# A change to a kernel

A Trainium2 kernel in raw Bass. Each change is traced through the code before it is run; then its result is given, and at the end why.

## The inputs

From the reference program:

~~~python
kernel_name = 'mk_vit_tower_d1_tok_img4096_r4_4be77d'
~~~

The reference program's inputs, by name, type and shape:

~~~text
x: float32 [64, 64, 64, 2]
L0_tok_A_abslog: float32 [64, 64]
L0_tok_A_phase: float32 [64, 64]
L0_attn_Wqkv: float32 [1024, 1088]
L0_attn_Wo: float32 [1024, 1024]
L0_ffn_A_w: float32 [512, 1024]
L0_ffn_B_w: float32 [1024, 512]
L0_ffn_Wq_w: float32 [16, 1024]
L0_ffn_keys: float32 [64, 16]
~~~

## The kernel

This version passes the check below. Parts that the changes do not touch are left out, as marked.

~~~python
import math
from contextlib import ExitStack
import numpy as np
import concourse.bass as bass
from concourse import mybir
F32 = mybir.dt.float32
F16 = mybir.dt.float16
I32 = mybir.dt.int32
ALU = mybir.AluOpType
ACT = mybir.ActivationFunctionType
AX = mybir.AxisListType.X
RMAX = bass.bass_isa.ReduceOp.max
P = 128
BATCH, SEQ, HID = 64, 64, 1024
MODES = 64
HEADS, DH = 32, 32
NE, RANK, TOPK, RDIM = 64, 8, 16, 16
BOT = NE * RANK
KT = HID // P
ZT = BOT // P
WO_PARTS = 4
TILES = BATCH * SEQ // P
EPS = 1e-5
SOFT_SCALE = DH ** -0.5
FFN_SCALE = 32 / TOPK
HALF = 512
NQ, NA, NB = 4, 16, 16
TK = NA + NB + NQ
HC = 4
CHUNKS = SEQ // HC
A_COLS, Q_COLS, B_COLS = slice(0, NA), slice(NA, NA + NQ), slice(NA + NQ, TK)
ROUND = 12582912.0
ROUND_13 = 1536.0
TWO_PI_HI = 6.28125
TWO_PI_LO = 2 * math.pi - TWO_PI_HI
TURN = 6.283185
TAKEN = -3.0e38
FIRST, LAST = -1, TILES + 1
STEADY = (3, TILES - 2)
def has(part, i):
    lo, hi = {"next": (-1, TILES - 2), "attn": (0, TILES - 1), "proj": (1, TILES), "ffn": (2, TILES + 1)}[part]
    return lo <= i <= hi
BANKS = {
    "turn": [("x2_0", "ffn"), ("x2_1", "ffn"), ("qT_0", "attn"), ("qT_1", "attn"),
             ("zT", "ffn"), ("x1_0", "next"), ("x1_1", "next")],
    "wide0": [("q_0", "attn"), ("z", "ffn"), ("f_1", "ffn"), ("o_1", "proj")],
    "wide1": [("q_1", "attn"), ("f_0", "ffn"), ("o_0", "proj")],
    "small": [("kv", "attn"), ("kT", "attn"), ("r", "ffn")],
    "sc0": [("s_0", "attn"), ("p_0", "attn"), ("a_0", "attn")],
    "sc1": [("s_1", "attn"), ("p_1", "attn"), ("a_1", "attn")],
    "sc2": [("s_2", "attn"), ("p_2", "attn")],
    "sc3": [("s_3", "attn"), ("p_3", "attn")],
}
BANK_OF = {user: bank for bank, users in BANKS.items() for user, _ in users}
def uses_before(user, i):
    users = BANKS[BANK_OF[user]]
    at = [u for u, _ in users].index(user)
    if not isinstance(i, int):
        return (i - STEADY[0]) * len(users) + uses_before(user, STEADY[0])
    return (sum(has(part, j) for j in range(FIRST, i) for _, part in users)
            + sum(has(part, i) for _, part in users[:at]))
def wait(eng, sem, value):
    if isinstance(value, int) and value <= 0:
        return
    eng.wait_ge(sem, value)
def steps(eng, body):
    for i in range(FIRST, STEADY[0]):
        body(i, lambda part, i=i: has(part, i))
    with eng.Fori(STEADY[0], STEADY[1]) as i:
        body(i, lambda part: True)
    for i in range(STEADY[1], LAST + 1):
        body(i, lambda part, i=i: has(part, i))
def vit_layer(nc, x, abslog, phase, wqkv, wo, aw, bw, wq, keys,
              ident_c, alibi_c, times_c, out):
    ctx = ExitStack()
    with ctx:
        def sb(name, shape, dt=F32):
            return ctx.enter_context(nc.sbuf_tensor(name, shape, dt))
        def sem(name):
            return ctx.enter_context(nc.semaphore(name))
        h_dram = nc.dram_tensor("h_rows", [BATCH * SEQ, HID], F32, kind="Internal").ap()
        QKV = HID + 2 * DH
        wqkv_s = sb("wqkv_s", [P, 2, KT, QKV], F16)
        wa_s = sb("wa_s", [P, 2, KT, BOT], F16)
        wr_s = sb("wr_s", [P, 2, KT, NE], F16)
        wb_s = sb("wb_s", [P, 2, ZT, HID], F16)
        wo_s = sb("wo_s", [P, 2, KT, HID], F16)
        stage = sb("stage", [P, KT * QKV])
        stage_a = wb_s[:, :, :, :].rearrange("p s k n -> p (s k n)").bitcast(F32)
        ident = sb("ident", [P, P])
        scales = sb("scales", [P, 5, 8])
        consts = sb("consts", [P, 8])
        keys_s = sb("keys_s", [P, RDIM])
        keysT_s = sb("keysT_s", [RDIM, NE])
        wq_s = sb("wq_s", [RDIM, HID])
        RW, QW, AW, OW, BW = range(5)
        ARENA = 17600
        arena = sb("arena", [P, ARENA])
        top = [0]
        def take(cols, dt=F32, rows=P):
            at = top[0]
            n = cols if dt == F32 else (cols + 1) // 2
            top[0] += n
            assert top[0] <= ARENA, top[0]
            v = arena[0:rows, at:at + n]
            return v if dt == F32 else v.bitcast(dt)
        al_s, ph_s = take(MODES, rows=SEQ), take(MODES, rows=SEQ)
        xin = [take(HC * 2 * MODES, rows=BATCH) for _ in range(2)]
# ... lines 109 to 112 left out
        quarter = take(2)
        vtab = [take(SEQ * TK).rearrange("p (h k) -> p h k", k=TK) for _ in range(2)]
        gtab = [take(SEQ * NQ).rearrange("p (h q) -> p h q", q=NQ) for _ in range(2)]
        RW_ = NA * NB
        DW_ = NQ * BATCH
        at_parts = top[0]
        r_full, d_full = ([take(HC * RW_) for _ in range(2)] for _ in range(2))
        r_term, d_term = take(HC * RW_), take(HC * DW_)
        krow = [take(HC * HALF) for _ in range(2)]
        top[0] = at_parts
        turn, turn_abs, etab = (take(SEQ * TK).rearrange("p (h k) -> p h k", k=TK) for _ in range(3))
        top[0] = 0
        h_in = take(HID)
        h_res = take(HID)
        h_mid = take(HID)
        h_out = take(HID)
        xn1, xn2 = h_in, take(HID)
        x1T = take(2 * HID, F16).rearrange("p (s k t) -> p s k t", s=2, k=KT)
        x2T = take(2 * HID, F16).rearrange("p (s k t) -> p s k t", s=2, k=KT)
        attT = take(2 * HID, F16).rearrange("p (s k t) -> p s k t", s=2, k=KT)
        zT = take(2 * BOT, F16).rearrange("p (s k t) -> p s k t", s=2, k=ZT)
        q_then_p = take(HEADS * SEQ)
        q_row = q_then_p[:, 0:HID]
        qT = q_then_p[:, HID:2 * HID].bitcast(F16).rearrange("p (s g t) -> p s g t", s=2, g=KT)
        pT = q_then_p.rearrange("p (u t) -> p u t", t=P)
        k_rep = take(4 * DH)
        k_blk = take(2 * 2 * 4 * SEQ, F16).rearrange("p (s b j k) -> p s b j k", s=2, b=2, j=4)
        v_blk = take(2 * 2 * DH).rearrange("p (b m) -> p b m", b=2)
        probs = take(HEADS * SEQ)
        alibi = take(HEADS * SEQ)
        smax, ssum, srec = take(HEADS), take(HEADS), take(HEADS)
# ... lines 144 to 151 left out
        ps = ctx.enter_context(nc.psum_tensor("ps", [P, 8, HALF], F32))
# ... lines 153 to 155 left out
        passed = sem("passed")
        const_in = sem("const_in")
        tab_in = sem("tab_in")
        x_in = [sem(f"x_in{n}") for n in range(2)]
# ... lines 160 to 192 left out
        blocks_zero = sem("blocks_zero")
        alibi_in = sem("alibi_in")
        h_loaded = sem("h_loaded")
        hres_loaded = sem("hres_loaded")
        out_stored = sem("out_stored")
        stats1, stats2 = sem("stats1"), sem("stats2")
        mv_ready = [sem("mean_var1"), sem("mean_var2")]
        rsd = [sem("rstd_steps1"), sem("rstd_steps2")]
        xn1_ready, xn2_ready = sem("xn1_ready"), sem("xn2_ready")
        hi_done = sem("hi_done")
        keys_copied = sem("keys_copied")
        keys_hi = sem("keys_hi")
        max_ready = sem("max_ready")
        shifted = sem("shifted")
        exps_done = sem("exps_done")
        sums = sem("sums")
        probs_ready = sem("probs_ready")
        route = sem("route")
        route_exp = sem("route_exp")
        PREPS = [(AW, g, 0) for g in range(KT)] + [(BW, g, part) for g in range(ZT) for part in range(HID // HALF)]
        def ffn_weight(w):
            if w == AW:
                return stage_a.rearrange("p (m k) -> p m k", m=ZT), wa_s
            return stage[:, 0:ZT * HID].rearrange("p (m k) -> p m k", m=KT), wb_s
        HI = [("x2_0", "ffn"), ("x2_1", "ffn"), ("qT_0", "attn"), ("qT_1", "attn"), ("zT", "ffn"), ("x1_0", "next"), ("x1_1", "next"),
              ("a_0", "attn"), ("a_1", "attn")]
        def hi_after(user, i):
            at = [u for u, _ in HI].index(user)
            if not isinstance(i, int):
                return (i - STEADY[0]) * len(HI) + hi_after(user, STEADY[0])
            return (sum(has(part, j) for j in range(FIRST, i) for _, part in HI)
                    + sum(has(part, i) for _, part in HI[:at + 1]))
        def filled(eng, user, i):
            wait(eng, full[BANK_OF[user]], uses_before(user, i) + 1)
        def emptied(eng, user, i):
            wait(eng, free[BANK_OF[user]], uses_before(user, i) + 1)
        def take_bank(eng, user, i):
            wait(eng, free[BANK_OF[user]], uses_before(user, i))
        def phase1_over(eng):
            eng.wait_ge(krow_ready, SEQ)
            for b in range(2):
                eng.wait_ge(k_stored[b], 64 * CHUNKS // 2)
        def apart(eng):
            eng.sem_inc(passed)
        block = ctx.enter_context(nc.Block())
        @block.sync
        def _(sp):
            for dst, src in ((ident[:, :], ident_c), (al_s, abslog), (ph_s, phase)):
                sp.dma_start(dst, src).then_inc(const_in, 16)
            sp.dma_start(times, times_c).then_inc(tab_in, 16)
            sp.dma_start(keys_s[0:NE, :], keys).then_inc(const_in, 16)
            sp.dma_start(wq_s[:, :], wq).then_inc(const_in, 16)
            x_v = x.rearrange("c h n t -> c (h n t)")
            def load_x(n, buf):
                w = HC * 2 * MODES
                sp.dma_start(xin[buf], x_v[:, bass.ds(n * w, w)]).then_inc(x_in[buf], 16)
            load_x(0, 0)
            load_x(1, 1)
            sp.dma_start(stage[:, :].rearrange("p (k n) -> p k n", k=KT),
                         wqkv.rearrange("(k p) n -> p k n", p=P)).then_inc(wqkv_in, 16)
            sp.dma_start(stage_a.rearrange("p (m k) -> p m k", m=ZT),
                         aw.rearrange("(m p) k -> p m k", p=P)).then_inc(a_in, 16)
            def next_x(n, b):
                wait(sp, xT_ready, n + 1)
                load_x(n + 2, b)
            k_v = h_dram.rearrange("(c h) (qh ql r) -> ql c h qh r", h=SEQ, ql=2, r=RW_)
            def store_k(n, b):
                wait(sp, krow_ready, HC * (n + 1))
                src = krow[b].rearrange("p (h q r) -> p h q r", h=HC, q=2)
                for ql in range(2):
                    for qh in range(2):
                        sp.dma_start(k_v[ql, :, bass.ds(n * HC, HC), qh, :],
                                     src[ql * BATCH:(ql + 1) * BATCH, :, qh, :]).then_inc(k_stored[b], 16)
            next_x(0, 0)
            for n in range(1, 6):
                next_x(n, n % 2)
                store_k(n - 1, (n - 1) % 2)
            with sp.Fori(3, 3 + KT // 2) as j:
                for b in range(2):
                    n = 2 * j + b
                    next_x(n, b)
                    store_k(n - 1, 1 - b)
                    wait(sp, wqkv_lo, n - 5)
                    sp.dma_start(stage[:, bass.ds((n - 6) * HID, HID)],
                                 wo[bass.ds((n - 6) * P, P), :]).then_inc(wo_in, 16)
            for n in range(6 + KT, CHUNKS):
                store_k(n - 1, (n - 1) % 2)
            store_k(CHUNKS - 1, 1)
            phase1_over(sp)
            def load(dst, tile, done):
                sp.dma_start(dst, h_dram[bass.ds(tile * P, P), :]).then_inc(done, 16)
            load(h_in, 0, h_loaded)
            sp.dma_start(alibi, alibi_c).then_inc(alibi_in, 16)
            def step(i, on):
                if isinstance(i, int) and i == 0:
                    sp.wait_ge(wo_lo, WO_PARTS // 2)
                    sp.dma_start(stage[:, 0:ZT * HID].rearrange("p (m k) -> p m k", m=KT),
                                 bw.rearrange("(m p) k -> p m k", p=P)).then_inc(b_in, 16)
                if on("next"):
                    if not isinstance(i, int) or i + 2 < TILES:
                        filled(sp, "x1_1", i)
                        load(h_in, i + 2, h_loaded)
                if on("ffn"):
                    emptied(sp, "f_0", i)
                    apart(sp)
                    emptied(sp, "f_1", i)
                    sp.dma_start(out[bass.ds((i - 2) * P, P), :], h_out).then_inc(out_stored, 16)
                if on("attn"):
                    if on("proj"):
                        emptied(sp, "o_0", i)
                        apart(sp)
                        emptied(sp, "o_1", i)
                    load(h_res, i, hres_loaded)
            steps(sp, step)
            sp.wait_ge(out_stored, 16 * TILES)
        @block.tensor
        def _(pe):
            eye = ident[:, :]
            pe.wait_ge(const_in, 16 * 5)
            for src, at in ((al_s, 0), (ph_s, 1)):
                for half in range(2):
                    mm = pe.matmul(ps[half * 64:half * 64 + 64, at, 0:SEQ], src, ident[0:SEQ, 0:SEQ],
                                   start=True, stop=True)
            mm.then_inc(poles_T, 1)
            pe.matmul(ps[0:RDIM, 2, 0:NE], keys_s[0:NE, :], ident[0:NE, 0:NE],
                      start=True, stop=True).then_inc(keys_T, 1)
            pe.wait_ge(keys_Ts, 1)
# ... lines 320 to 324 left out
            def chunk_turn(n, j, b):
                pe.wait_ge(x_in[b], 16 * (j + 1))
                wait(pe, d_parts_ready, n - 1)
                apart(pe)
                v = xin[b].rearrange("c (h n t) -> c h t n", h=HC, t=2)
                for t in range(2):
                    for h in range(HC):
                        for half in range(2):
                            mm = pe.matmul(ps[half * 64:half * 64 + 64, b, (t * HC + h) * 64:(t * HC + h + 1) * 64],
                                           v[:, h, t, :], ident[0:BATCH, 0:BATCH], start=True, stop=True)
                mm.then_inc(xT_ready, 1)
            def chunk_contract(n, b):
                wait(pe, r_ready, n + 1)
                wait(pe, d_ready, n + 1)
                for h in range(HC):
                    wait(pe, krow_ready, HC * (n - 1) + h + 1)
                    for q in range(2):
                        mm = pe.matmul(ps[:, 4 + h, q * RW_:(q + 1) * RW_],
                                       d_full[b][:, h * DW_ + q * P:h * DW_ + (q + 1) * P],
                                       r_full[b][:, h * RW_:(h + 1) * RW_], start=True, stop=True)
                    mm.then_inc(k_ready, 1)
# ... lines 346 to 358 left out
            def prepare(n):
                w, g, part = PREPS[n]
                src, _ = ffn_weight(w)
                if n in (0, KT):
                    pe.wait_ge(wscale, w + 1)
                if KT <= n < KT + 4:
                    take_bank(pe, f"s_{n % 4}", 1)
                wait(pe, prep_free, n - 3)
                for m in range(4):
                    mm = pe.transpose(bank[f"sc{n % 4}"][:, m * P:(m + 1) * P],
                                      src[:, 4 * part + m, g * P:(g + 1) * P], eye)
                mm.then_inc(prep_full, 1)
# ... lines 371 to 373 left out
            PASSES = ((0, 0), (0, 1), (1, 0))
            def product(dst, xt, w, ktiles, cols):
                return product_part(dst, xt, w, ktiles, cols, 0, ktiles)
            def product_part(dst, xt, w, ktiles, cols, k0, k1):
                for k in range(k0, k1):
                    for n, (s, ws) in enumerate(PASSES):
                        mm = pe.matmul(dst, xt[:, s, k, :], w[:, ws, k, cols],
                                       start=(k == 0 and n == 0), stop=(k == ktiles - 1 and n == 2))
                return mm
            def fill(user, i, mm):
                mm.then_inc(full[BANK_OF[user]], 1)
            def turn(user, i, src, k0, nk):
                take_bank(pe, user, i)
                for k in range(nk):
                    mm = pe.transpose(bank[BANK_OF[user]][:, k * P:(k + 1) * P],
                                      src[:, (k0 + k) * P:(k0 + k + 1) * P], eye)
                fill(user, i, mm)
            def step(i, on):
                if isinstance(i, int) and i == 0:
                    pe.wait_ge(wqkv_lo, KT)
                    pe.wait_ge(router_lo, 1)
                    pe.wait_ge(blocks_zero, 1)
                preparing = isinstance(i, int) and i == 1
                if on("attn"):
                    emptied(pe, "x1_1", i - 1)
                    take_bank(pe, "kv", i)
                    fill("kv", i, product(bank["small"][:, 0:2 * DH], x1T, wqkv_s, KT, slice(HID, QKV)))
                if on("attn"):
                    take_bank(pe, "q_0", i)
                    for k in range(KT):
                        mm = product_part(bank["wide0"], x1T, wqkv_s, KT, slice(0, HALF), k, k + 1)
                        if k == KT - 1:
                            fill("q_0", i, mm)
                        if preparing and k % 2:
                            prepare(KT + k // 2)
                    wait(pe, keys_copied, i + 1)
                    turn("kT", i, k_rep, 0, 1)
                if on("ffn"):
                    wait(pe, xn2_ready, i - 1)
                    turn("x2_0", i, xn2, 0, 4)
                if on("attn"):
                    take_bank(pe, "q_1", i)
                    product_part(bank["wide1"], x1T, wqkv_s, KT, slice(HALF, HID), 0, 4)
                    if preparing:
                        for n in (4, 5):
                            prepare(KT + n)
                if on("ffn"):
                    turn("x2_1", i, xn2, 4, 4)
                if on("attn"):
                    fill("q_1", i, product_part(bank["wide1"], x1T, wqkv_s, KT, slice(HALF, HID), 4, KT))
                if preparing:
                    for n in (6, 7):
                        prepare(KT + n)
                    pe.wait_ge(prep_free, len(PREPS))
                if on("ffn"):
                    emptied(pe, "x2_1", i)
                    take_bank(pe, "r", i)
                    fill("r", i, product(bank["small"][:, 0:NE], x2T, wr_s, KT, slice(0, NE)))
                    take_bank(pe, "z", i)
                    product_part(bank["wide0"], x2T, wa_s, KT, slice(0, BOT), 0, 2)
                if on("attn"):
                    emptied(pe, "q_0", i)
                    turn("qT_0", i, q_row, 0, 4)
                if on("ffn"):
                    product_part(bank["wide0"], x2T, wa_s, KT, slice(0, BOT), 2, 6)
                if on("attn"):
                    emptied(pe, "q_1", i)
                    turn("qT_1", i, q_row, 4, 4)
                if on("ffn"):
                    fill("z", i, product_part(bank["wide0"], x2T, wa_s, KT, slice(0, BOT), 6, KT))
                def scores(n):
                    take_bank(pe, f"s_{n}", i)
                    emptied(pe, f"qT_{n // 2}", i)
                    if n == 0:
                        emptied(pe, "kT", i)
                    for g in range(2):
                        for b in range(2):
# ... lines 451 to 456 left out
                if on("attn"):
                    scores(0)
                    scores(1)
                if on("ffn"):
                    emptied(pe, "z", i)
                    turn("zT", i, zg, 0, ZT)
                if on("attn"):
                    scores(2)
                    scores(3)
                if on("ffn"):
                    emptied(pe, "zT", i)
                    take_bank(pe, "f_0", i)
                    product_part(bank["wide1"], zT, wb_s, ZT, slice(0, HALF), 0, 2)
                if on("next"):
                    wait(pe, xn1_ready, i + 2)
                    turn("x1_0", i, xn1, 0, 4)
                if on("ffn"):
                    fill("f_0", i, product_part(bank["wide1"], zT, wb_s, ZT, slice(0, HALF), 2, ZT))
                    take_bank(pe, "f_1", i)
                    product_part(bank["wide0"], zT, wb_s, ZT, slice(HALF, HID), 0, 2)
                if on("next"):
                    turn("x1_1", i, xn1, 4, 4)
                if on("ffn"):
                    fill("f_1", i, product_part(bank["wide0"], zT, wb_s, ZT, slice(HALF, HID), 2, ZT))
                if on("proj"):
                    if isinstance(i, int) and i == 1:
                        pe.wait_ge(wo_lo, WO_PARTS)
                    emptied(pe, "a_1", i - 1)
                    take_bank(pe, "o_0", i)
                    fill("o_0", i, product(bank["wide1"], attT, wo_s, KT, slice(0, HALF)))
                    take_bank(pe, "o_1", i)
                    fill("o_1", i, product(bank["wide0"], attT, wo_s, KT, slice(HALF, HID)))
                if on("attn"):
# ... lines 490 to 496 left out
                    for u in range(4):
                        emptied(pe, f"p_{u}", i)
                        if u == 0:
                            emptied(pe, "kv", i)
                        att = bank[f"sc{u // 2}"].rearrange("p (c b t) -> p c b t", c=4, b=2)
                        for b in range(2):
# ... lines 503 to 510 left out
        def _(act):
            cp = ACT.Copy
            act.wait_ge(keys_T, 1)
            act.activation(keysT_s[:, :], ps[0:RDIM, 2, 0:NE], cp).then_inc(keys_Ts, 1)
            act.wait_ge(exponent_ready, 1)
            act.activation(etab, etab, ACT.Exp).then_inc(exp_done, 1)
# ... lines 517 to 532 left out
            def chunk(n, j, b):
                if not isinstance(j, int) or j > 0:
                    act.wait_ge(k_stored[b], 64 * j)
                for h in range(HC):
                    wait(act, k_ready, HC * n + h + 1)
                    act.activation(krow[b][:, h * HALF:(h + 1) * HALF], ps[:, 4 + h, :], cp).then_inc(krow_ready, 1)
            for b in range(2):
                chunk(b, 0, b)
# ... lines 541 to 550 left out
            def prepare(n):
                w, g, part = PREPS[n]
                act.wait_ge(prep_full, n + 1)
                act.activation(ffn_weight(w)[1][:, 0, g, part * HALF:(part + 1) * HALF], bank[f"sc{n % 4}"], cp,
                               scale=scales[:, w, 4:5]).then_inc(prep_hi, 1)
            def split_wo(m):
                n = KT // WO_PARTS
                act.activation(wo_s[:, 0, m * n:(m + 1) * n, :],
                               stage[:, m * n * HID:(m + 1) * n * HID].rearrange("p (k n) -> p k n", n=HID), cp,
                               scale=scales[:, OW, 4:5]).then_inc(wo_hi, 1)
            act.wait_ge(wscale, AW + 1)
            for n in range(KT):
                prepare(n)
            phase1_over(act)
            def hi(user, i, dst):
                filled(act, user, i)
                act.activation(dst, bank[BANK_OF[user]], cp).then_inc(hi_done, 1)
            def evac(user, i, dst):
                filled(act, user, i)
                act.activation(dst, bank[BANK_OF[user]], cp).then_inc(free[BANK_OF[user]], 1)
            def halves(t, k0, nk):
                return t[:, 0, k0:k0 + nk, :].rearrange("p k t -> p (k t)")
            def step(i, on):
                preparing = isinstance(i, int) and i == 1
                if on("attn"):
                    filled(act, "kv", i)
                    act.activation(k_rep.rearrange("p (j d) -> p j d", j=4),
                                   bank["small"][:, 0:DH].unsqueeze(1).broadcast_to([P, 4, DH]),
                                   cp).then_inc(keys_copied, 1)
                    for b in range(2):
                        for m in range(2):
                            ins = act.activation(v_blk[m * 64:(m + 1) * 64, b, m * DH:(m + 1) * DH],
                                                 bank["small"][b * 64:(b + 1) * 64, DH:2 * DH], cp)
                    ins.then_inc(free["small"], 1)
                    if preparing:
                        for n in range(4):
                            prepare(KT + n)
                    if isinstance(i, int) and i == 0:
                        act.wait_ge(wscale, OW + 1)
                        split_wo(0)
                    evac("q_0", i, q_row[:, 0:HALF])
                    filled(act, "kT", i)
                    for j in range(4):
                        rows = slice(j * 32, j * 32 + 32)
                        ins = act.activation(k_blk[rows, 0, :, j, :],
                                             bank["small"][rows, 0:P].rearrange("p (b k) -> p b k", b=2), cp)
                    ins.then_inc(keys_hi, 1)
                    if isinstance(i, int) and i == 0:
                        split_wo(1)
                if on("ffn"):
                    hi("x2_0", i, halves(x2T, 0, 4))
                    hi("x2_1", i, halves(x2T, 4, 4))
                if on("attn"):
                    if preparing:
                        for n in range(4, 8):
                            prepare(KT + n)
                    evac("q_1", i, q_row[:, HALF:HID])
                    hi("qT_0", i, halves(qT, 0, 4))
                if on("ffn"):
                    wait(act, route, 8 * (i - 2) + 6)
                    act.activation(r_exp, r_exp, ACT.Exp).then_inc(route_exp, 1)
                if on("attn"):
                    hi("qT_1", i, halves(qT, 4, 4))
                    if isinstance(i, int) and i == 0:
                        split_wo(2)
                if on("ffn"):
                    filled(act, "zT", i)
                    act.activation(halves(zT, 0, ZT), bank["turn"], cp).then_inc(hi_done, 1)
                if on("next"):
                    hi("x1_0", i, halves(x1T, 0, 4))
                    hi("x1_1", i, halves(x1T, 4, 4))
                if on("attn"):
                    for n in range(2):
                        wait(act, shifted, 2 * i + n + 1)
                        v = probs[:, n * 1024:(n + 1) * 1024]
                        act.activation(v, v, ACT.Exp).then_inc(exps_done, 1)
                    if isinstance(i, int) and i == 0:
                        split_wo(3)
                    for u in range(4):
                        evac(f"p_{u}", i, pT[:, 4 * u:4 * u + 4, :].rearrange("p u t -> p (u t)"))
                    for u in range(2):
                        hi(f"a_{u}", i, halves(attT, 4 * u, 4))
            steps(act, step)
        @block.gpsimd
        def _(pool):
            def link(ins, n):
                ins.then_inc(pool_steps, 1)
                pool.wait_ge(pool_steps, n)
# ... lines 639 to 645 left out
            def scale_of_all(w):
                pool.wait_ge(wmax, w + 1)
                pool.partition_all_reduce(scales[:, w, 1:2], scales[:, w, 0:1], P, RMAX).then_inc(wmax_all, 1)
# ... lines 649 to 666 left out
            def chunk(n, b):
                wait(pool, r_parts_ready, n + 1)
                pool.tensor_tensor(r_full[b], r_full[b], r_term, ALU.add).then_inc(r_ready, 1)
                wait(pool, d_parts_ready, n + 1)
                pool.tensor_tensor(d_full[b], d_full[b], d_term, ALU.add).then_inc(d_ready, 1)
# ... lines 672 to 699 left out
            def step(i, on):
                if on("next"):
                    rstd(0, i + 1)
                if isinstance(i, int) and i == -1:
                    scale_of_all(OW)
                if on("proj"):
                    rstd(1, i - 1)
                if isinstance(i, int) and i == 0:
                    scale_of_all(BW)
            steps(pool, step)
        @block.vector
        def _(dve):
            cnt = [0]
            def link(ins):
                cnt[0] += 1
                ins.then_inc(dve_steps, 1)
                dve.wait_ge(dve_steps, cnt[0])
            def wrap(dst, src, n_):
                link(dve.tensor_scalar(n_, src, 1 / (2 * math.pi), ROUND, ALU.mult, ALU.add))
                link(dve.tensor_scalar(n_, n_, ROUND, None, ALU.subtract))
                link(dve.scalar_tensor_tensor(dst, n_, -TWO_PI_HI, src, ALU.mult, ALU.add))
                link(dve.scalar_tensor_tensor(dst, n_, -TWO_PI_LO, dst, ALU.mult, ALU.add))
# ... lines 722 to 746 left out
            link(dve.tensor_scalar(turn_abs, turn, ROUND, ROUND, ALU.add, ALU.subtract))
            dve.tensor_tensor(turn, turn, turn_abs, ALU.subtract).then_inc(turn_ready, 1)
            dve.wait_ge(turn_ready, 1)
            dve.tensor_scalar(turn_abs.bitcast(I32), turn.bitcast(I32), 0x7FFFFFFF, None,
                              ALU.bitwise_and).then_inc(turn_ready, 1)
            def weight_max(w, view):
                dve.tensor_reduce(scales[:, w, 0:1], view, AX, ALU.max, apply_absolute_value=True).then_inc(wmax, 1)
            def weight_scale(w):
                dve.wait_ge(wmax_all, w + 1)
                link(dve.tensor_scalar(scales[:, w, 1:2], scales[:, w, 1:2], 1e-30, None, ALU.max))
                link(dve.tensor_scalar(scales[:, w, 2:3].bitcast(I32), scales[:, w, 1:2].bitcast(I32),
                                       0x7F800000, None, ALU.bitwise_and))
                link(dve.reciprocal(scales[:, w, 3:4], scales[:, w, 2:3]))
                link(dve.tensor_scalar(scales[:, w, 5:6], scales[:, w, 2:3], 0.125, None, ALU.mult))
                dve.tensor_scalar(scales[:, w, 4:5], scales[:, w, 3:4], 8.0, None, ALU.mult).then_inc(wscale, 1)
                dve.wait_ge(wscale, w + 1)
# ... lines 763 to 784 left out
            dve.tensor_tensor(gtab[0], gtab[0], tmp[0], ALU.add).then_inc(tabs_ready, 1)
            dve.tensor_tensor(gtab[1], gtab[1], tmp[1], ALU.subtract).then_inc(tabs_ready, 1)
            dve.wait_ge(tabs_ready, 2)
            dve.wait_ge(router_hi, 1)
            dve.scalar_tensor_tensor(wr_s[:, 1, :, :].rearrange("p k e -> p (k e)"), ps[:, 3, :], scales[:, RW, 4:5],
                                     wr_s[:, 0, :, :].rearrange("p k e -> p (k e)"),
                                     ALU.mult, ALU.subtract).then_inc(router_lo, 1)
            def chunk(n, b):
                hs = bass.ds(n * HC, HC)
                def r_product(dst, v):
                    alpha = vtab[v][:, hs, A_COLS].unsqueeze(3).broadcast_to([P, HC, NA, NB])
                    beta = vtab[v][:, hs, B_COLS].unsqueeze(2).broadcast_to([P, HC, NA, NB])
                    return dve.tensor_tensor(dst.rearrange("p (h a b) -> p h a b", h=HC, a=NA), alpha, beta, ALU.mult)
                def d_product(dst, v):
                    xs = ps[:, b, v * HC * 64:(v + 1) * HC * 64].rearrange("p (h c) -> p h c", h=HC)
                    return dve.tensor_tensor(dst.rearrange("p (h q c) -> p h q c", h=HC, q=NQ),
                                             xs.unsqueeze(2).broadcast_to([P, HC, NQ, BATCH]),
                                             gtab[v][:, hs, :].unsqueeze(3).broadcast_to([P, HC, NQ, BATCH]), ALU.mult)
# ... lines 803 to 818 left out
            with dve.Fori(2, 2 + KT // 2) as j:
                for b in range(2):
# ... lines 821 to 823 left out
                    dve.scalar_tensor_tensor(
                        wqkv_s[:, 1, k, :], stage[:, :].rearrange("p (k n) -> p k n", k=KT)[:, k, :],
                        scales[:, QW, 4:5], wqkv_s[:, 0, k, :], ALU.mult, ALU.subtract).then_inc(wqkv_lo, 1)
            with dve.Fori(2 + KT // 2, CHUNKS // 2) as j:
                for b in range(2):
# ... lines 829 to 837 left out
            def prepare(n):
                w, g, part = PREPS[n]
                cols, dst = slice(part * HALF, (part + 1) * HALF), ffn_weight(w)[1]
                dve.wait_ge(prep_hi, n + 1)
                dve.scalar_tensor_tensor(dst[:, 1, g, cols], bank[f"sc{n % 4}"], scales[:, w, 4:5],
                                         dst[:, 0, g, cols], ALU.mult, ALU.subtract).then_inc(prep_free, 1)
            for n in range(KT):
                prepare(n)
            link(dve.scalar_tensor_tensor(c_score, inv[QW], SOFT_SCALE, inv[QW], ALU.mult, ALU.mult))
            phase1_over(dve)
            def lo(user, i, t, k0, nk):
                wait(dve, hi_done, hi_after(user, i))
                dve.tensor_tensor(t[:, 1, k0:k0 + nk, :].rearrange("p k t -> p (k t)"), bank[BANK_OF[user]],
                                  t[:, 0, k0:k0 + nk, :].rearrange("p k t -> p (k t)"),
                                  ALU.subtract).then_inc(free[BANK_OF[user]], 1)
            def norm_stats(l, src, n):
                for k in range(2):
                    dve.bn_stats(bn[:, l, 6 * k:6 * k + 6], src[:, k * HALF:(k + 1) * HALF]).then_inc(stats1, 1)
                wait(dve, stats1, 2 * (n + 1))
                apart(dve)
                dve.bn_aggr(mv[:, l, :], bn[:, l, :]).then_inc(mv_ready[l], 1)
            def normalise(l, src, dst, n, done):
                wait(dve, rsd[l], 6 * (n + 1))
                dve.tensor_scalar(dst, src, mv[:, l, 0:1], rs[:, l, 5:6], ALU.subtract, ALU.mult).then_inc(done, 1)
            def split_wo(m):
                n = KT // WO_PARTS
                cols = slice(m * n * HID, (m + 1) * n * HID)
                dve.wait_ge(wo_hi, m + 1)
                dve.scalar_tensor_tensor(wo_s[:, 1, m * n:(m + 1) * n, :].rearrange("p k n -> p (k n)"),
                                         stage[:, cols], scales[:, OW, 4:5],
                                         wo_s[:, 0, m * n:(m + 1) * n, :].rearrange("p k n -> p (k n)"),
                                         ALU.mult, ALU.subtract).then_inc(wo_lo, 1)
            def step(i, on):
                if on("next"):
                    wait(dve, h_loaded, 16 * (i + 2))
                    norm_stats(0, h_in, i + 1)
                if on("attn"):
                    wait(dve, keys_hi, i + 1)
                    for j in range(4):
                        rows = slice(j * 32, j * 32 + 32)
                        ins = dve.tensor_tensor(k_blk[rows, 1, :, j, :],
                                                bank["small"][rows, 0:P].rearrange("p (b k) -> p b k", b=2),
                                                k_blk[rows, 0, :, j, :], ALU.subtract)
                    ins.then_inc(free["small"], 1)
                if on("ffn"):
                    lo("x2_0", i, x2T, 0, 4)
                    lo("x2_1", i, x2T, 4, 4)
                if on("next"):
                    normalise(0, h_in, xn1, i + 1, xn1_ready)
                if isinstance(i, int) and i == 0:
                    split_wo(0)
                if isinstance(i, int) and i == 1:
                    for n in range(KT, len(PREPS)):
                        prepare(n)
                if on("ffn"):
                    t = i - 2
                    filled(dve, "r", i)
                    base = 8 * t
                    dve.tensor_scalar(r_sc, bank["small"][:, 0:NE], inv[RW], None, ALU.mult).then_inc(free["small"], 1)
                    emptied(dve, "r", i)
                    apart(dve)
                    dve.max(m8a, r_sc).then_inc(route, 1)
                    wait(dve, route, base + 1)
                    apart(dve)
                    dve.match_replace(r_w1, m8a, r_sc, TAKEN).then_inc(route, 1)
                    wait(dve, route, base + 2)
                    apart(dve)
                    dve.max(m8b, r_w1).then_inc(route, 1)
                    wait(dve, route, base + 3)
                    apart(dve)
                    dve.match_replace(r_w2, m8b, r_w1, TAKEN).then_inc(route, 1)
                    wait(dve, route, base + 4)
                    dve.tensor_scalar(r_sel, r_w2, TAKEN, None, ALU.is_equal).then_inc(route, 1)
                    dve.tensor_scalar(r_exp, r_sc, m8a[:, 0:1], None, ALU.subtract).then_inc(route, 1)
                    wait(dve, route_exp, t + 1)
                    dve.scalar_tensor_tensor(r_gate, r_exp, 1.0, r_sel, ALU.mult, ALU.mult,
# ... lines 914 to 928 left out
                def biased(n):
                    filled(dve, f"s_{n}", i)
                    cols = slice(n * HALF, (n + 1) * HALF)
                    dve.scalar_tensor_tensor(probs[:, cols], bank[f"sc{n}"], c_score, alibi[:, cols],
                                             ALU.mult, ALU.add).then_inc(free[f"sc{n}"], 1)
                p3 = probs.rearrange("p (h k) -> p h k", h=HEADS)
                def row_max(n):
                    emptied(dve, f"s_{2 * n + 1}", i)
                    hh = slice(n * 16, (n + 1) * 16)
                    dve.tensor_reduce(smax[:, hh], p3[:, hh, :], AX, ALU.max).then_inc(max_ready, 1)
                if on("attn"):
                    if isinstance(i, int) and i == 0:
                        dve.wait_ge(alibi_in, 16)
                    biased(0)
                    biased(1)
                if on("ffn"):
                    lo("zT", i, zT, 0, ZT)
                if on("attn"):
                    row_max(0)
                    biased(2)
                    biased(3)
                if on("attn"):
                    row_max(1)
                if on("next"):
                    lo("x1_0", i, x1T, 0, 4)
                def result(n, user):
                    filled(dve, user, i)
                    cols = slice(n * HALF, (n + 1) * HALF)
                    dve.scalar_tensor_tensor(h_out[:, cols], bank[BANK_OF[user]], c_ffn, h_mid[:, cols],
                                             ALU.mult, ALU.add).then_inc(free[BANK_OF[user]], 1)
                if on("ffn"):
                    wait(dve, out_stored, 16 * (i - 2))
                    result(0, "f_0")
                if on("attn"):
                    for n in range(2):
                        wait(dve, max_ready, 2 * i + n + 1)
                        hh = slice(n * 16, (n + 1) * 16)
                        dve.tensor_tensor(p3[:, hh, :], p3[:, hh, :],
                                          smax[:, hh].unsqueeze(2).broadcast_to([P, 16, SEQ]),
                                          ALU.subtract).then_inc(shifted, 1)
                if on("next"):
                    lo("x1_1", i, x1T, 4, 4)
                if on("ffn"):
                    result(1, "f_1")
                if on("attn"):
                    for n in range(2):
                        hh = slice(n * 16, (n + 1) * 16)
                        wait(dve, exps_done, 2 * i + n + 1)
                        dve.tensor_reduce(ssum[:, hh], p3[:, hh, :], AX, ALU.add).then_inc(sums, 1)
                        wait(dve, sums, 4 * i + 2 * n + 1)
                        dve.reciprocal(srec[:, hh], ssum[:, hh]).then_inc(sums, 1)
                        wait(dve, sums, 4 * i + 2 * n + 2)
                        for u in (2 * n, 2 * n + 1):
                            hh = slice(u * 8, (u + 1) * 8)
                            dve.tensor_tensor(p3[:, hh, :], p3[:, hh, :],
                                              srec[:, hh].unsqueeze(2).broadcast_to([P, 8, SEQ]),
                                              ALU.mult).then_inc(probs_ready, 1)
                if isinstance(i, int) and i == 0:
                    dve.wait_ge(b_in, 16)
                    weight_max(BW, stage[:, 0:ZT * HID])
                    weight_scale(BW)
                    link(dve.scalar_tensor_tensor(c_ffn, inv[AW], FFN_SCALE, inv[BW], ALU.mult, ALU.mult))
                if on("proj"):
                    wait(dve, hres_loaded, 16 * i)
                    for n, user in ((0, "o_0"), (1, "o_1")):
                        filled(dve, user, i)
                        cols = slice(n * HALF, (n + 1) * HALF)
                        dve.scalar_tensor_tensor(h_mid[:, cols], bank[BANK_OF[user]], c_proj, h_res[:, cols],
# ... lines 997 to 1018 left out
def _slopes(n):
    base = 2.0 ** (-2.0 ** (-(math.log2(n) - 3)))
    return (base ** np.arange(1, n + 1, dtype=np.float64)).astype(np.float32)
def _constants():
    ident = np.eye(P, dtype=np.float32)
    pos = np.arange(SEQ)
    bias = _slopes(HEADS)[None, :, None] * (pos[None, None, :] - pos[:, None, None]).astype(np.float32)
    bias = np.where(pos[None, None, :] <= pos[:, None, None], bias, np.float32(-1e30)).astype(np.float32)
    alibi = np.concatenate([bias, bias]).reshape(P, HEADS * SEQ)
    powers = np.zeros((2, TK), np.float32)
    for cols, unit in ((A_COLS, NB), (Q_COLS, NA * NB), (B_COLS, 1)):
        powers[1, cols] = np.arange(cols.stop - cols.start)
        powers[0, cols] = unit * powers[1, cols]
    times = np.ascontiguousarray(np.broadcast_to(powers.reshape(-1), (P, 2 * TK)))
    return {"ident": ident, "alibi": alibi, "times": times}
_INS = ["x", "L0_tok_A_abslog", "L0_tok_A_phase", "L0_attn_Wqkv", "L0_attn_Wo",
        "L0_ffn_A_w", "L0_ffn_B_w", "L0_ffn_Wq_w", "L0_ffn_keys"]
def kernel(**inputs):
# ... lines 1037 to 1040 left out
    for name, a in [(n, inputs[n]) for n in _INS] + list(_constants().items()):
        a = np.ascontiguousarray(a)
        arrays[f"in_{name}"] = a
        args.append(nc.dram_tensor(f"in_{name}", a.shape, mybir.dt.from_np(a.dtype), kind="ExternalInput").ap())
    out = nc.dram_tensor("out_rows", [BATCH * SEQ, HID], F32, kind="ExternalOutput").ap()
# ... lines 1046 to 1049 left out
~~~

## The check

Each version is built for the chip and then run in the instruction-level simulator with its race detector on. The run must end, and the outputs must be finite and agree with the reference within bounds. A version can fail by a data race, a semaphore race, a deadlock, NaN or inf, wrong values, a read of memory that it has not written, or a refusal by the build. The simulator fills memory that was never written with NaN and refuses most reads of bytes that still belong to an earlier tile.

## Change 1, to the kernel above

~~~diff
--- before.py
+++ after.py
@@ -41,8 +41,7 @@
     lo, hi = {"next": (-1, TILES - 2), "attn": (0, TILES - 1), "proj": (1, TILES), "ffn": (2, TILES + 1)}[part]
     return lo <= i <= hi
 BANKS = {
-    "turn": [("x2_0", "ffn"), ("x2_1", "ffn"), ("qT_0", "attn"), ("qT_1", "attn"),
-             ("zT", "ffn"), ("x1_0", "next"), ("x1_1", "next")],
+    "turn": [("qT_0", "attn"), ("qT_1", "attn"), ("zT", "ffn")],
     "wide0": [("q_0", "attn"), ("z", "ffn"), ("f_1", "ffn"), ("o_1", "proj")],
     "wide1": [("q_1", "attn"), ("f_0", "ffn"), ("o_0", "proj")],
     "small": [("kv", "attn"), ("kT", "attn"), ("r", "ffn")],
@@ -92,9 +91,8 @@
         consts = sb("consts", [P, 8])
         keys_s = sb("keys_s", [P, RDIM])
         keysT_s = sb("keysT_s", [RDIM, NE])
-        wq_s = sb("wq_s", [RDIM, HID])
         RW, QW, AW, OW, BW = range(5)
-        ARENA = 17600
+        ARENA = 18624
         arena = sb("arena", [P, ARENA])
         top = [0]
         def take(cols, dt=F32, rows=P):
@@ -119,6 +117,7 @@
         r_full, d_full = ([take(HC * RW_) for _ in range(2)] for _ in range(2))
         r_term, d_term = take(HC * RW_), take(HC * DW_)
         krow = [take(HC * HALF) for _ in range(2)]
+        wq_s = krow[1][0:RDIM, 0:HID]
         top[0] = at_parts
         turn, turn_abs, etab = (take(SEQ * TK).rearrange("p (h k) -> p h k", k=TK) for _ in range(3))
         top[0] = 0
@@ -131,6 +130,7 @@
         x2T = take(2 * HID, F16).rearrange("p (s k t) -> p s k t", s=2, k=KT)
         attT = take(2 * HID, F16).rearrange("p (s k t) -> p s k t", s=2, k=KT)
         zT = take(2 * BOT, F16).rearrange("p (s k t) -> p s k t", s=2, k=ZT)
+        x_rows = take(2 * HID, F16)
         q_then_p = take(HEADS * SEQ)
         q_row = q_then_p[:, 0:HID]
         qT = q_then_p[:, HID:2 * HID].bitcast(F16).rearrange("p (s g t) -> p s g t", s=2, g=KT)
@@ -199,6 +199,8 @@
         mv_ready = [sem("mean_var1"), sem("mean_var2")]
         rsd = [sem("rstd_steps1"), sem("rstd_steps2")]
         xn1_ready, xn2_ready = sem("xn1_ready"), sem("xn2_ready")
+        x1_hi, x1_lo, x1_turned = sem("x1_hi"), sem("x1_lo"), sem("x1_turned")
+        x2_hi, x2_lo, x2_turned = sem("x2_hi"), sem("x2_lo"), sem("x2_turned")
         hi_done = sem("hi_done")
         keys_copied = sem("keys_copied")
         keys_hi = sem("keys_hi")
@@ -214,8 +216,7 @@
             if w == AW:
                 return stage_a.rearrange("p (m k) -> p m k", m=ZT), wa_s
             return stage[:, 0:ZT * HID].rearrange("p (m k) -> p m k", m=KT), wb_s
-        HI = [("x2_0", "ffn"), ("x2_1", "ffn"), ("qT_0", "attn"), ("qT_1", "attn"), ("zT", "ffn"), ("x1_0", "next"), ("x1_1", "next"),
-              ("a_0", "attn"), ("a_1", "attn")]
+        HI = [("qT_0", "attn"), ("qT_1", "attn"), ("zT", "ffn"), ("a_0", "attn"), ("a_1", "attn")]
         def hi_after(user, i):
             at = [u for u, _ in HI].index(user)
             if not isinstance(i, int):
@@ -241,7 +242,7 @@
                 sp.dma_start(dst, src).then_inc(const_in, 16)
             sp.dma_start(times, times_c).then_inc(tab_in, 16)
             sp.dma_start(keys_s[0:NE, :], keys).then_inc(const_in, 16)
-            sp.dma_start(wq_s[:, :], wq).then_inc(const_in, 16)
+            sp.dma_start(wq_s, wq).then_inc(const_in, 16)
             x_v = x.rearrange("c h n t -> c (h n t)")
             def load_x(n, buf):
                 w = HC * 2 * MODES
@@ -288,9 +289,19 @@
                     sp.wait_ge(wo_lo, WO_PARTS // 2)
                     sp.dma_start(stage[:, 0:ZT * HID].rearrange("p (m k) -> p m k", m=KT),
                                  bw.rearrange("(m p) k -> p m k", p=P)).then_inc(b_in, 16)
+                if on("ffn"):
+                    wait(sp, x2_lo, i - 1)
+                    if not isinstance(i, int) or i > 2:
+                        filled(sp, "z", i - 1)
+                    apart(sp)
+                    sp.dma_start_transpose(x2T.rearrange("p s k t -> p (s k) t"), x_rows).then_inc(x2_turned, 16)
                 if on("next"):
+                    wait(sp, x1_lo, i + 2)
+                    if on("attn"):
+                        filled(sp, "q_1", i)
+                    apart(sp)
+                    sp.dma_start_transpose(x1T.rearrange("p s k t -> p (s k) t"), x_rows).then_inc(x1_turned, 16)
                     if not isinstance(i, int) or i + 2 < TILES:
-                        filled(sp, "x1_1", i)
                         load(h_in, i + 2, h_loaded)
                 if on("ffn"):
                     emptied(sp, "f_0", i)
@@ -395,7 +406,7 @@
                     pe.wait_ge(blocks_zero, 1)
                 preparing = isinstance(i, int) and i == 1
                 if on("attn"):
-                    emptied(pe, "x1_1", i - 1)
+                    wait(pe, x1_turned, 16 * (i + 1))
                     take_bank(pe, "kv", i)
                     fill("kv", i, product(bank["small"][:, 0:2 * DH], x1T, wqkv_s, KT, slice(HID, QKV)))
                 if on("attn"):
@@ -408,17 +419,12 @@
                             prepare(KT + k // 2)
                     wait(pe, keys_copied, i + 1)
                     turn("kT", i, k_rep, 0, 1)
-                if on("ffn"):
-                    wait(pe, xn2_ready, i - 1)
-                    turn("x2_0", i, xn2, 0, 4)
                 if on("attn"):
                     take_bank(pe, "q_1", i)
                     product_part(bank["wide1"], x1T, wqkv_s, KT, slice(HALF, HID), 0, 4)
                     if preparing:
                         for n in (4, 5):
                             prepare(KT + n)
-                if on("ffn"):
-                    turn("x2_1", i, xn2, 4, 4)
                 if on("attn"):
                     fill("q_1", i, product_part(bank["wide1"], x1T, wqkv_s, KT, slice(HALF, HID), 4, KT))
                 if preparing:
@@ -426,7 +432,7 @@
                         prepare(KT + n)
                     pe.wait_ge(prep_free, len(PREPS))
                 if on("ffn"):
-                    emptied(pe, "x2_1", i)
+                    wait(pe, x2_turned, 16 * (i - 1))
                     take_bank(pe, "r", i)
                     fill("r", i, product(bank["small"][:, 0:NE], x2T, wr_s, KT, slice(0, NE)))
                     take_bank(pe, "z", i)
@@ -467,15 +473,10 @@
                     emptied(pe, "zT", i)
                     take_bank(pe, "f_0", i)
                     product_part(bank["wide1"], zT, wb_s, ZT, slice(0, HALF), 0, 2)
-                if on("next"):
-                    wait(pe, xn1_ready, i + 2)
-                    turn("x1_0", i, xn1, 0, 4)
                 if on("ffn"):
                     fill("f_0", i, product_part(bank["wide1"], zT, wb_s, ZT, slice(0, HALF), 2, ZT))
                     take_bank(pe, "f_1", i)
                     product_part(bank["wide0"], zT, wb_s, ZT, slice(HALF, HID), 0, 2)
-                if on("next"):
-                    turn("x1_1", i, xn1, 4, 4)
                 if on("ffn"):
                     fill("f_1", i, product_part(bank["wide0"], zT, wb_s, ZT, slice(HALF, HID), 2, ZT))
                 if on("proj"):
@@ -572,6 +573,10 @@
                 return t[:, 0, k0:k0 + nk, :].rearrange("p k t -> p (k t)")
             def step(i, on):
                 preparing = isinstance(i, int) and i == 1
+                if on("ffn"):
+                    wait(act, xn2_ready, i - 1)
+                    wait(act, x1_turned, 16 * (i + 1))
+                    act.activation(x_rows[:, 0:HID], xn2, cp).then_inc(x2_hi, 1)
                 if on("attn"):
                     filled(act, "kv", i)
                     act.activation(k_rep.rearrange("p (j d) -> p j d", j=4),
@@ -597,9 +602,6 @@
                     ins.then_inc(keys_hi, 1)
                     if isinstance(i, int) and i == 0:
                         split_wo(1)
-                if on("ffn"):
-                    hi("x2_0", i, halves(x2T, 0, 4))
-                    hi("x2_1", i, halves(x2T, 4, 4))
                 if on("attn"):
                     if preparing:
                         for n in range(4, 8):
@@ -613,12 +615,16 @@
                     hi("qT_1", i, halves(qT, 4, 4))
                     if isinstance(i, int) and i == 0:
                         split_wo(2)
+                if on("next"):
+                    wait(act, xn1_ready, i + 2)
+                    if on("ffn"):
+                        wait(act, x2_turned, 16 * (i - 1))
+                    elif on("attn"):
+                        wait(act, x1_turned, 16 * (i + 1))
+                    act.activation(x_rows[:, 0:HID], xn1, cp).then_inc(x1_hi, 1)
                 if on("ffn"):
                     filled(act, "zT", i)
                     act.activation(halves(zT, 0, ZT), bank["turn"], cp).then_inc(hi_done, 1)
-                if on("next"):
-                    hi("x1_0", i, halves(x1T, 0, 4))
-                    hi("x1_1", i, halves(x1T, 4, 4))
                 if on("attn"):
                     for n in range(2):
                         wait(act, shifted, 2 * i + n + 1)
@@ -880,8 +886,8 @@
                                                 k_blk[rows, 0, :, j, :], ALU.subtract)
                     ins.then_inc(free["small"], 1)
                 if on("ffn"):
-                    lo("x2_0", i, x2T, 0, 4)
-                    lo("x2_1", i, x2T, 4, 4)
+                    wait(dve, x2_hi, i - 1)
+                    dve.tensor_tensor(x_rows[:, HID:2 * HID], xn2, x_rows[:, 0:HID], ALU.subtract).then_inc(x2_lo, 1)
                 if on("next"):
                     normalise(0, h_in, xn1, i + 1, xn1_ready)
                 if isinstance(i, int) and i == 0:
@@ -950,7 +956,8 @@
                 if on("attn"):
                     row_max(1)
                 if on("next"):
-                    lo("x1_0", i, x1T, 0, 4)
+                    wait(dve, x1_hi, i + 2)
+                    dve.tensor_tensor(x_rows[:, HID:2 * HID], xn1, x_rows[:, 0:HID], ALU.subtract).then_inc(x1_lo, 1)
                 def result(n, user):
                     filled(dve, user, i)
                     cols = slice(n * HALF, (n + 1) * HALF)
@@ -966,8 +973,6 @@
                         dve.tensor_tensor(p3[:, hh, :], p3[:, hh, :],
                                           smax[:, hh].unsqueeze(2).broadcast_to([P, 16, SEQ]),
                                           ALU.subtract).then_inc(shifted, 1)
-                if on("next"):
-                    lo("x1_1", i, x1T, 4, 4)
                 if on("ffn"):
                     result(1, "f_1")
                 if on("attn"):
~~~

### Trace

1. Diff hunks in order.
 - BANKS["turn"] drops x2_0, x2_1, x1_0, x1_1. Three users remain: qT_0, qT_1, zT.
 - `wq_s` loses its own tensor and becomes `krow[1][0:RDIM, 0:HID]`. ARENA goes from 17600 to 18624.
 - New `x_rows = take(2 * HID, F16)` sits between zT and q_then_p.
 - New semaphores: x1_hi, x1_lo, x1_turned, x2_hi, x2_lo, x2_turned.
 - HI shrinks to five users.
 - The wq DMA now writes the view.
 - SP gains two transposing DMAs, x_rows to x2T and x_rows to x1T. The h_in load loses `filled(sp, "x1_1", i)`.
 - PE waits on x1_turned and x2_turned, and loses four `turn` calls and the waits on xn1_ready and xn2_ready.
 - ACT writes x_rows[:, 0:HID] from xn2 (step start) and from xn1 (after qT_1), and loses four `hi` calls.
 - DVE writes x_rows[:, HID:2*HID] twice per step, and loses four `lo` calls.

2. Does SBUF still hold everything? Bytes per partition: wqkv_s 34816, wa_s 16384, wr_s 2048, wb_s 16384, wo_s 32768, stage 34816, ident 512, scales 160, consts 32, keys_s 64, keysT_s 256. These sum to 138240. The arena is 18624 * 4 = 74496, for a total of 212736 against about 208 KiB. Before, it was 138240 + 4096 + 70400 = 212736. The removed 4096 equals the added 1024 words, so space is unchanged.

3. Does the arena assert hold? x_rows is 2048 fp16 = 1024 words. The second layout grows by 1024 and the limit grows by 1024. The first layout is unchanged, because `wq_s` takes no words.

4. Is wq_s overwritten before its use? From at_parts, r_full and d_full take 4096 words, the two terms 2048, krow[0] covers 6144..8191, and krow[1] starts at 8192. turn, turn_abs and etab cover 3 * 64 * 36 = 6912 words, so they stop short of krow[1]. The first writer of krow[1] is ACT's chunk 1, after k_ready from PE. The router lines (320 to 324) are left out; they stand before PE's chunk code. A use of wq_s there comes before any k_ready.

5. Layout of the transpose. x_rows is [t, s*1024 + k*128 + p]; the destination `x1T.rearrange("p s k t -> p (s k) t")` is [p, 16, t]. Element [p, s*8+k, t] takes x_rows[t, (s*8+k)*128 + p], which is what `product` reads as xt[:, s, k, :]. The data is fp16, partitions are 128, the destination is SBUF and the issuer is SP, so the limits in the Trainium skill's DMA page (HWDGE, 2-byte, multiple of 16) are met. Both transposes are issued from SP, so there is one transposing stream.

6. Can x1T be overwritten while PE reads it? PE's last read of tile i is the q_1 product. SP has `filled(sp, "q_1", i)` before the transpose. At i = -1 there is no reader, and SP has passed phase1_over. For x2T the last read is z of the previous step, and `filled(sp, "z", i - 1)` guards it from i = 3 on. For symbolic i = 3, uses_before gives uses_before(z,3) - 4, which agrees with the integer value because step 2 uses all four wide0 entries. Closed.

7. Is h_in reloaded too early, now that its old wait is gone? SP waits `x1_lo, i + 2`. DVE raises x1_lo after reading xn1, and before that waits x1_hi, raised by ACT's read. Both readers are finished, so the load is safe.

8. Is xn2 rewritten too early? DVE reads it in step i after x2_hi, hence after ACT's read, and rewrites it later in the proj part of that step. That is ordered.

9. x_rows reuse in a middle step, i = 10. ACT's x2 write waits xn2_ready 9 and x1_turned 176. Transposes of x1 issued in steps -1..9 number 11, giving 176. SP transposes x2 after x2_lo 9, reaching x2_turned 16*9 = 144. ACT's x1 write waits 16*(10-1) = 144. DVE's lo half follows x1_hi, then SP transposes again. The chain is exact and no cycle shows.

10. First steps. At i = -1 ACT takes neither extra wait; x1_lo reaches 1 and SP waits 1; x1_turned becomes 16. At i = 0 PE waits 16. ACT's x1 write takes the `elif` branch and waits 16*1 = 16. At i = 2, the first ffn, ACT waits xn2_ready 1 and x1_turned 48; steps -1, 0 and 1 give 48. Good.

11. Last steps. TILES = 64*64/128 = 32. "next" runs from -1 to 30, which is 32 transposes, so x1_turned ends at 512. "ffn" runs from 2 to 33. `steps` unrolls i = 30..33. The ACT line in `if on("ffn")` is `wait(act, x1_turned, 16 * (i + 1))`, with no test for "next" in the step before.
 - i = 30: waits 496, met by steps -1..29.
 - i = 31: waits 512, met by the transpose of step 30.
 - i = 32: waits 16*33 = 528. Step 31 has no "next", so nothing adds to 512.
 - i = 33 would want 544.
 Does any other instruction raise x1_turned? The only `.then_inc(x1_turned, 16)` is in SP's "next" part. So ACT stops for ever at i = 32, before its x2_hi increment.

12. What follows from that stop? At i = 32 DVE waits `x2_hi, i - 1` = 31, while ACT has raised only 30 (steps 2..31). SP waits x2_lo 31, and PE waits x2_turned 16*31. All four stand still, and SP's final `out_stored` 16*32 is never reached.

13. Remaining places. `hi_after` and `uses_before` shrink together with the removed `hi`, `lo` and `turn` calls, so the turn bank counts stay consistent. The dtype of `x_rows[:, HID:2*HID]` is fp16, written from an fp32 difference on DVE, which is legal in SBUF.

14. Weighing. The orderings of x_rows, x1T, x2T, h_in and xn2 close in every traced step. The ACT wait for 528 against a final 512 is certain on every schedule. The forecast is that the run stalls in step 32 as a deadlock.

Verdict before the run: it deadlocks (chance of passing: 3 in 100).

### Result

The version deadlocked.

~~~text
DeadlockException: Deadlock detected!
simulate(): machine quiescent with 10 timeline(s) still parked — deadlock:
  The program has branches, so an instruction said to be still to come may never run.
  Core 0: ACT is stuck at I-3209 (Activation, kernel.py:579): x1_turned (Sem177) is 512 and must be >= 528. Everything found on this core that adds to it has run; SP I-344 (DmaTransposeAnt, kernel.py:303) is the last in program order.
  Core 0: PL is stuck at I-3486 (EventSemaphore, just before kernel.py:694): mean_var2 (Sem170) is 31 and must be >= 32. DVE I-4651 (BNStatsAggregate, kernel.py:1007) would add 1, but comes 26 instructions after I-4608, where DVE is stuck.
  Core 0: PE is stuck at I-2527 (EventSemaphore, just before kernel.py:391): x2_turned (Sem180) is 480 and must be >= 496. SP I-368 (DmaTransposeAnt, kernel.py:297) would add 16, but comes 1 instruction after I-367, where SP is stuck; 1 more instruction would add to it.
  Core 0: SP is stuck at I-367 (EventSemaphore, just before kernel.py:297): x2_lo (Sem179) is 30 and must be >= 31. DVE I-4608 (TensorTensor, kernel.py:890) would add 1, but DVE is stuck at it; 1 more instruction would add to it.
  Core 0: DVE i
~~~

## Trying a fix

Step 11 found this: ACT at I-3209 needs `x1_turned` 528 but it is 512. The waits of PE, SP, PL follow; the DVE line is cut. From step 32 the write needs `x2_turned`, `16 * (i - 2)`, because the previous step's x2 transpose last read `x_rows`.

~~~diff
--- before.py
+++ after.py
@@ -576,5 +576,8 @@
                 if on("ffn"):
                     wait(act, xn2_ready, i - 1)
-                    wait(act, x1_turned, 16 * (i + 1))
+                    if not isinstance(i, int) or i < TILES:
+                        wait(act, x1_turned, 16 * (i + 1))
+                    else:
+                        wait(act, x2_turned, 16 * (i - 2))
                     act.activation(x_rows[:, 0:HID], xn2, cp).then_inc(x2_hi, 1)
                 if on("attn"):
~~~

Step 32 now waits for 480, which the message shows reached, and step 33 for 496, which SP adds in step 32. Each further increment of `x2_turned` follows that ACT write through `x2_hi` and `x2_lo`, so the counts cannot race. No space changes. The remaining risk is a value fault that the deadlock hid, chiefly the block order of the three-dimensional transpose destination; step 5 supports that order. Chance of passing: 85 in 100.

The patched version passed the check.

The run confirms that the stall is gone, that the deadlock hid no second fault that this check finds, and that step 5's block order holds in the simulator; the patched version was not run on a chip. The patch cures the fault and gives up nothing of the change. "the write needs `x2_turned`" is too strong: PE's wait for `x2_turned` before z, and ACT's `zT` copy after z, already order the rewrite, so the run does not show that wait to be necessary.

## Why change 1 failed

The deciding rule comes from the code: a target above the sum of all increments is never met. A chip would hang at the same wait (not run). Before the change, PE's transposes of xn2 waited through `take_bank`, whose target comes from `uses_before`. That function counts a user only where `has(part, j)` is true, so the entries of "next" stopped adding to the target when "next" ended, while those of the other parts still did.

The trace in hindsight. The forecast was right, and by the real cause. Step 11 decided it, and step 12 named the stops of SP, PE and DVE that follow. It left out Pool, which is stuck as well, since DVE never reaches its proj part of step 32.

Step 4 rested on left-out router lines for the use of `wq_s`, and step 8 on left-out proj lines for the rewrite of xn2. The patched version has both pieces of code unchanged and passed in the simulator, which settles them there only.

To carry over. When a software-pipelined loop gains a wait whose target grows with the step, and the increments belong to a part that ends earlier than the waiting part, compute the target in the unrolled last steps against the final total of the increments.
